# A change to a kernel

A Trainium2 kernel in Tile. Each change is traced through the code before it is run; then its result is given, and at the end why.

## The kernel

This version passes the check below. Parts that the changes do not touch are left out, as marked.

~~~python
from contextlib import ExitStack
import concourse.bass as bass
import concourse.tile as tile
from concourse import mybir
from concourse.masks import make_identity
from concourse._compat import with_exitstack
F32 = mybir.dt.float32
BF16 = mybir.dt.bfloat16
AF = mybir.ActivationFunctionType
ALU = mybir.AluOpType
AX = mybir.AxisListType
HEADS = 8
DH = 64
EPS = 1e-5
FMAX = 3.4028234663852886e38
RND = 12582912.0
GROUP = 4
CAPS = (192,) * 8 + (128,) * 8
F16 = mybir.dt.float16
F8 = mybir.dt.float8e4
def order_batches(ctx, tc, sh, mask, x, context):
    nc = tc.nc
    P = 128
    B, J = mask.shape
    S = x.shape[1]
    NJ = 6
    TJ = J // NJ
    const = sh.const
    sel = ctx.enter_context(tc.tile_pool(name="sel", bufs=1))
    ps = ctx.enter_context(tc.tile_pool(name="ps_sel", bufs=1, space=bass.MemoryType.PSUM))
    m8 = sel.tile([B, J], mask.dtype, name="m8")
    nc.sync.dma_start(m8, mask)
    m = sel.tile([B, J], F16, name="m")
    def numbers(tile, pattern, base, step):
        nc.gpsimd.iota(
            tile, pattern=pattern, base=base, channel_multiplier=step, allow_small_or_imprecise_dtypes=True
        )
    number = sel.tile([B, 1], F32, name="number")
    numbers(number, [[0, 1]], 0, 1)
    across = sel.tile([B, B], F32, name="across")
    numbers(across, [[1, B]], 0, 0)
    number_of = sel.tile([B, P], F16, name="number_of")
    numbers(number_of, [[0, P]], 0, 1)
    spread_no = sel.tile([P, 4, 8], F32, name="spread_no")
    start = sel.tile([P, B], F32, name="start")
    numbers(start, [[-S, B]], 0, 0)
    at = sel.tile([P, 4, 8], F32, name="at_token")
    numbers(at, [[7 * P, 4], [P, 8]], 0, 1)
    def spread(dst, src, first, second):
        by4 = src.rearrange("p (g s) -> p g s", s=4)
        first.tensor_copy(
            dst.rearrange("p g (s two) -> p g s two", two=2), by4.unsqueeze(3).to_broadcast([P, 4, 4, 2])
        )
        first.tensor_copy(dst[96:128, :, 1:2], by4[96:128, :, 1:2])
        first.tensor_copy(dst[64:128, :, 3:4], by4[64:128, :, 2:3])
        second.tensor_copy(dst[32:64, :, 5:6], by4[32:64, :, 3:4])
        second.tensor_copy(dst[64:128, :, 5:6], by4[64:128, :, 3:4])
    sh.place = const.tile([P, 192], BF16, name="place")
    sh.place_f = const.tile([P, 320], BF16, name="place_f")
    spread(spread_no, start, nc.gpsimd, nc.gpsimd)
    nc.gpsimd.tensor_tensor(at, at, spread_no, ALU.add)
    tri = sel.tile([TJ, TJ], BF16, name="tri")
    nc.gpsimd.memset(tri, 1.0)
    nc.gpsimd.affine_select(
        out=tri, in_=tri, compare_op=ALU.is_ge, fill=0.0, base=0, pattern=[[1, TJ]], channel_multiplier=-1
    )
    sh.one = one = const.tile([TJ, TJ], BF16, name="one")
    nc.gpsimd.memset(one, 1.0)
    cap = sel.tile([1, B], F32, name="cap")
    nc.gpsimd.memset(cap[:, :8], CAPS[0] + 0.5)
    nc.gpsimd.memset(cap[:, 8:], CAPS[8] + 0.5)
    kept = sel.tile([B, 1], F32, name="kept_of")
    nc.vector.tensor_reduce(kept, m8, AX.X, ALU.add)
    nc.scalar.copy(m, m8)
    numbers(sh.place, [[1, 192]], 0, 0)
    numbers(sh.place_f[:, :192], [[1, 192]], 0, 0)
    numbers(sh.place_f[:, 192:], [[1, P]], 0, 0)
    key = sel.tile([B, 1], F32, name="key")
    nc.vector.scalar_tensor_tensor(key, kept, float(B), number, ALU.mult, ALU.add)
    diag = sel.tile([B, B], F32, name="diag")
    keyed = nc.vector.tensor_scalar(diag, sh.ident[:B, :B], key, None, ALU.mult).ins
    pk = ps.tile([B, B], F32, name="pk")
    nc.tensor.matmul(pk, lhsT=sh.ones[:B, :B], rhs=diag, start=True, stop=True)
    above = sel.tile([B, B], F32, name="above")
    nc.vector.tensor_scalar(above, pk, key, None, ALU.is_gt)
    rank = sel.tile([B, 1], F32, name="rank")
    nc.vector.tensor_reduce(rank, above, AX.X, ALU.add)
    perm = sel.tile([B, B], F16, name="perm")
    nc.vector.tensor_scalar(perm, across, rank, None, ALU.is_equal)
    kept_bc = sel.tile([B, P], F16, name="kept_bc")
    with tc.issue_after(keyed):
        nc.vector.tensor_scalar(kept_bc, sh.ones[:B, :], kept, None, ALU.mult)
        nc.vector.tensor_copy(sh.ident16, sh.ident)
    po = ps.tile([P, 2, B], F32, name="po")
    nc.tensor.matmul(po[:, 0, :], lhsT=kept_bc, rhs=perm, start=True, stop=True)
    nc.tensor.matmul(po[:, 1, :], lhsT=number_of, rhs=perm, start=True, stop=True)
    pm = ps.tile([P, NJ, B], F32, name="pm")
    for n in range(NJ):
        nc.tensor.matmul(pm[:TJ, n, :], lhsT=m[:, n * TJ : (n + 1) * TJ], rhs=perm, start=True, stop=True)
    mT = sel.tile([TJ, NJ, B], BF16, name="mT")
    nc.scalar.copy(mT, pm[:TJ])
    pc = ps.tile([P, NJ, B], F32, name="pc")
    nc.tensor.matmul(pc[:TJ], lhsT=tri, rhs=mT, start=True, stop=False)
    for k in range(1, NJ):
        nc.tensor.matmul(pc[:TJ, k:, :], lhsT=one, rhs=mT[:, : NJ - k, :], start=False, stop=(k == NJ - 1))
    sh.upto = const.tile([TJ, NJ, B], F32, name="upto")
    nc.scalar.copy(sh.upto, pc[:TJ])
    sh.slots = const.tile([P, 2, B], F32, name="slots")
    nc.vector.tensor_copy(sh.slots, po)
    odd = sel.tile([1, 2, B], F32, name="odd")
    nc.vector.tensor_tensor(odd[:, 0, :], sh.slots[0:1, 0, :], cap, ALU.is_gt)
    nc.vector.tensor_scalar(odd[:, 1, :], sh.slots[0:1, 0, :], 0.5, None, ALU.is_lt)
    odds = sel.tile([1, 1], F32, name="odds")
    nc.vector.tensor_reduce(odds, odd, AX.XY, ALU.add)
    n_odd = const.tile([1, 1], mybir.dt.int32, name="n_odd")
    nc.vector.tensor_copy(n_odd, odds)
    sh.first = const.tile([P, B], F32, name="first")
    nc.scalar.activation(sh.first, sh.slots[:, 1, :], AF.Copy, scale=float(J))
    where = sel.tile([P, 4, 8], F32, name="where")
    spread(where, sh.slots[:, 1, :], nc.vector, nc.gpsimd)
    sh.token = const.tile([P, 4, 8], mybir.dt.int32, name="token")
    nc.vector.scalar_tensor_tensor(
        sh.token.rearrange("p g t -> p (g t)"),
        where.rearrange("p g t -> p (g t)"),
        float(S),
        at.rearrange("p g t -> p (g t)"),
        ALU.mult,
        ALU.add,
    )
    sh.n_odd = nc.values_load(n_odd[0:1, 0:1], min_val=0, max_val=2 * B)
class Shared:
    pass
@with_exitstack
def flamingo_gated_kernel(
    ctx: ExitStack,
    tc: tile.TileContext,
    x: bass.AP,
    context: bass.AP,
    mask: bass.AP,
    g_xattn: bass.AP,
    g_ffn: bass.AP,
    w_q: bass.AP,
    w_k: bass.AP,
    w_v: bass.AP,
    w_o: bass.AP,
    b_o: bass.AP,
    w1: bass.AP,
    b1: bass.AP,
    w2: bass.AP,
    b2: bass.AP,
    out: bass.AP,
):
    nc = tc.nc
    P = 128
    D = x.shape[2]
    C = context.shape[2]
    FF = w1.shape[0]
    ND, NC, NF = D // P, C // P, FF // P
    sh = Shared()
    sh.FF, sh.D = FF, D
    sh.const = const = ctx.enter_context(tc.tile_pool(name="const", bufs=1))
    sh.w1_dram, sh.w2_dram = w1, w2
    sh.ident = const.tile([P, P], F32, name="ident")
    sh.ident16 = const.tile([P, P], BF16, name="ident16")
    sh.ones = const.tile([P, P], F32, name="ones")
    sh.mhalf = const.tile([P, 2], F32, name="mhalf")
    sh.wk = const.tile([P, NC, D], F32, name="wk_sb")
    sh.wv = const.tile([P, NC, D], F32, name="wv_sb")
    sh.wq = const.tile([P, ND, D], F32, name="wq_sb")
    sh.wo = const.tile([P, ND, D], F32, name="wo_sb")
    sh.w1T = const.tile([P, ND, FF], F8, name="w1T")
    sh.w2T = const.tile([P, NF, D], F8, name="w2T")
    sh.bo = const.tile([P, D], F32, name="bo_bc")
    sh.b1 = const.tile([P, FF], F32, name="b1_bc")
    sh.b2 = const.tile([P, D], F32, name="b2_bc")
    sh.tgates = const.tile([P, 2], F32, name="tgates")
    gates = const.tile([P, 2], F32, name="gates")
    nc.gpsimd.memset(sh.ones, 1.0)
    make_identity(nc, sh.ident)
    with ExitStack() as stage:
        order_batches(stage, tc, sh, mask, x, context)
    nc.gpsimd.memset(sh.mhalf, -0.5)
    nc.sync.dma_start(sh.wq, w_q.rearrange("(c p) i -> p c i", p=P))
# ... lines 184 to 187 left out
    nc.scalar.activation(sh.tgates, gates, AF.Tanh)
    def late_loads(crossed):
        nc.sync.dma_start(sh.bo, b_o.partition_broadcast(P))
        nc.sync.dma_start(sh.b2, b2.partition_broadcast(P))
        by = w_o.rearrange("(c p) i -> p c i", p=P)
        if crossed:
            h = P // 2
            nc.sync.dma_start(sh.wo[:, 0:2, :], by[:, 0:2, :])
            nc.sync.dma_start(sh.wo[:h, 2:4, :], by[h:, 2:4, :])
            nc.sync.dma_start(sh.wo[h:, 2:4, :], by[:h, 2:4, :])
        else:
            nc.sync.dma_start(sh.wo, by)
        nc.sync.dma_start(sh.b1, b1.partition_broadcast(P))
    with tc.If(sh.n_odd == 0) as few:
        with ExitStack() as stage:
            compact_path(stage, tc, sh, x, context, out, late_loads)
    with few.Else():
        with ExitStack() as stage:
            late_loads(False)
            dense_path(stage, tc, sh, x, context, mask, out)
def ternary_weights(tc, sh, gen, evict):
    nc = tc.nc
    P = 128
    FF, D = sh.FF, sh.D
    w1, w2, w1T, w2T, ones, ident16, const = sh.w1_dram, sh.w2_dram, sh.w1T, sh.w2T, sh.ones, sh.ident16, sh.const
    inv_sw = []
    with tc.tile_pool(name="prep", bufs=2) as prep:
        NPC = 4
        W = FF * D // P // NPC
        for wi, wsrc in enumerate((w1, w2)):
            raws = []
            sums = const.tile([P, NPC], F32, name=f"wsums_{wi}")
            for k in range(NPC):
                raw = prep.tile([P, W], F32, tag="raw", name=f"raw_{wi}_{k}", bufs=6)
                rows = wsrc.shape[0] // NPC
                nc.sync.dma_start(
                    raw.rearrange("p (a d) -> p a d", d=wsrc.shape[1]),
                    wsrc[k * rows : (k + 1) * rows, :].rearrange("(a p) d -> p a d", p=P),
                )
                nc.vector.tensor_reduce(
                    sums[:, k : k + 1], raw, AX.X, ALU.add, apply_absolute_value=True
                )
                raws.append(raw)
            tot = const.tile([P, 1], F32, name=f"wtot_{wi}")
            nc.vector.tensor_reduce(tot, sums, AX.X, ALU.add)
            pt = gen([P, 1], F32, f"wtotp_{wi}")
            nc.tensor.matmul(pt, lhsT=ones, rhs=tot, start=True, stop=True)
            mean = const.tile([P, 1], F32, name=f"wmean_{wi}")
            nc.vector.tensor_scalar(mean, pt, 1.0 / (FF * D), 1e-5, ALU.mult, ALU.max)
            sw = const.tile([P, 1], F32, name=f"sw_{wi}")
            nc.vector.reciprocal(sw, mean)
            isw = const.tile([P, 1], F32, name=f"isw_{wi}")
            nc.vector.reciprocal(isw, sw)
            inv_sw.append(isw)
            for k in range(NPC):
                raw = raws[k]
                nc.vector.tensor_scalar(raw, raw, sw, -1.0, ALU.mult, ALU.max)
                nc.vector.tensor_scalar(raw, raw, 1.0, RND, ALU.min, ALU.add)
                wq16 = prep.tile([P, W], BF16, tag="wq16", name=f"wq16_{wi}_{k}")
                nc.scalar.activation(wq16, raw, AF.Copy, bias=-RND)
                if wi == 0:
                    for half in range(2):
# ... lines 250 to 257 left out
                        )
                else:
                    for half in range(2):
                        pt = gen([P, 8, P], BF16, f"w2p_{k}_{half}")
# ... lines 262 to 266 left out
def dense_path(ctx, tc, sh, x, context, mask, out):
    nc = tc.nc
    P = 128
    B, S, D = x.shape
    _, J, C = context.shape
    FF = sh.FF
    NQ = 2
    TQ = S // NQ
    NJ = 6
    TJ = J // NJ
    JH = J // 2
    ND = D // P
    NC = C // P
    NF = FF // P
    NP = HEADS // 2
    NB = 512
# ... lines 283 to 286 left out
    pa = ctx.enter_context(tc.tile_pool(name="pa", bufs=1))
    ps_sim = ctx.enter_context(tc.tile_pool(name="ps_sim", bufs=2, space=bass.MemoryType.PSUM))
    ps_gen = ctx.enter_context(tc.tile_pool(name="ps_gen", bufs=3, space=bass.MemoryType.PSUM))
    ps_av = ctx.enter_context(tc.tile_pool(name="ps_av", bufs=1, space=bass.MemoryType.PSUM))
    turn = [0]
    def evict(dst, src):
        turn[0] += 1
        kind = {"saturate": False} if dst.dtype == F8 else {}
        if turn[0] % 2:
            nc.vector.tensor_copy(dst, src, **kind)
        else:
            nc.scalar.copy(dst, src, **kind)
    def gen(shape, dtype, name):
        return ps_gen.tile(shape, dtype, tag="gen", name=name)
    def load_context(b):
        ctx_sb = pa.tile([TJ, NJ, C], F32, tag="ctx", name=f"ctx_{b}")
        nc.sync.dma_start(ctx_sb, context[b].rearrange("(n p) c -> p n c", p=TJ))
        return ctx_sb
    ctx0 = load_context(0)
    live = {}
    def steps_context(b, ctx_sb=None):
        st = live.setdefault(b, {})
        def load():
            st["ctx"] = ctx_sb if ctx_sb is not None else load_context(b)
            st["ctxT"] = pa.tile([P, NC, J], F32, tag="ctxT", name=f"ctxT_{b}")
            st["kT"] = pa.tile([P, NP, J], F32, tag="kv", name=f"kT_{b}", bufs=3)
        def trans(c, h):
            pt = gen([P, JH], F32, f"ctxp_{b}_{c}_{h}")
            for n in range(3):
                nc.tensor.transpose(
                    pt[:, n * TJ : (n + 1) * TJ],
                    st["ctx"][:, 3 * h + n, c * P : (c + 1) * P],
                    ident[:TJ, :TJ],
                )
            evict(st["ctxT"][:, c, h * JH : (h + 1) * JH], pt)
        def keys(p, h):
            pk = gen([P, JH], F32, f"kp_{b}_{p}_{h}")
            for c in range(NC):
                nc.tensor.matmul(
                    pk,
                    lhsT=wk_sb[:, c, p * P : (p + 1) * P],
                    rhs=st["ctxT"][:, c, h * JH : (h + 1) * JH],
                    start=(c == 0),
                    stop=(c == NC - 1),
                )
            evict(st["kT"][:, p, h * JH : (h + 1) * JH], pk)
# ... lines 333 to 336 left out
    def values(b):
        st = live[b]
        v_sb = pa.tile([TJ, NJ, D], F32, tag="kv", name=f"v_{b}", bufs=3)
# ... lines 340 to 355 left out
    pb = ctx.enter_context(tc.tile_pool(name="pb", bufs=1))
    def small(name, n=1):
        return pb.tile([TQ, n], F32, tag=f"s{n}", name=name, bufs=24 if n == 1 else 4)
    def rsqrt_into(dst, src, scale):
        nc.gpsimd.tensor_scalar(dst, src, scale, EPS, ALU.mult, ALU.add)
        nc.gpsimd.tensor_tensor(dst, dst, mhalf[:TQ, 0:1], ALU.pow)
    def layernorm(dst, src, name):
        stats = small(f"bs_{name}", 6)
        nc.vector.bn_stats(stats, src)
        mv = small(f"mv_{name}", 2)
        nc.vector.bn_aggr(mv, stats)
        rstd = small(f"rs_{name}")
        rsqrt_into(rstd, mv[:, 1:2], 1.0)
        nc.vector.tensor_scalar(dst, src, mv[:, 0:1], rstd, ALU.subtract, ALU.mult)
    def row(name):
        return pb.tile([TQ, D], F32, tag="row", name=name, bufs=4)
    def steps_query(b):
        st = live.setdefault(b, {})
        def load():
            st["y"] = []
            for q in range(NQ):
                y = pb.tile([TQ, D], F32, tag="y", name=f"y_{b}_{q}", bufs=2 * GROUP + 2)
                nc.sync.dma_start(y, x[b, q * TQ : (q + 1) * TQ, :])
                st["y"].append(y)
            mb = pb.tile([TQ, J], F32, tag="mask", name=f"mask_{b}", bufs=2)
            nc.gpsimd.dma_start(mb, mask[b].partition_broadcast(TQ))
            nc.gpsimd.tensor_scalar(mb, mb, -1.0, FMAX, ALU.add, ALU.mult)
            st["mask"] = mb
            st["qT"] = pb.tile([P, NP, S], F32, tag="qT", name=f"qT_{b}", bufs=2)
            st["xn"] = []
        def norm(q):
            xn = row(f"xn_{b}_{q}")
            layernorm(xn, st["y"][q], f"x_{b}_{q}")
            st["xn"].append(xn)
        def trans(q):
            if q == 0:
                st["xnT"] = pb.tile([P, ND, S], F32, tag="xnT", name=f"xnT_{b}", bufs=1)
            pt = gen([P, ND, TQ], F32, f"xnp_{b}_{q}")
            for d in range(ND):
                nc.tensor.transpose(
                    pt[:, d, :], st["xn"][q][:, d * P : (d + 1) * P], ident[:TQ, :TQ]
                )
            evict(st["xnT"][:, :, q * TQ : (q + 1) * TQ], pt)
        def query(p):
            pq = gen([P, S], F32, f"qp_{b}_{p}")
            for d in range(ND):
                nc.tensor.matmul(
                    pq,
                    lhsT=wq_sb[:, d, p * P : (p + 1) * P],
                    rhs=st["xnT"][:, d, :],
                    start=(d == 0),
                    stop=(d == ND - 1),
                )
            nc.scalar.mul(st["qT"][:, p, :], pq, DH**-0.5)
# ... lines 410 to 414 left out
    def scores(b, q, p):
        st = live[b]
        sims = [
            ps_sim.tile([TQ, 2, NB], F32, tag="sim", name=f"sim_{b}_{q}_{p}_{j}") for j in range(2)
# ... lines 419 to 428 left out
        if p == 0:
            st["sum", q] = pb.tile([TQ, HEADS], F32, tag="sum", name=f"sum_{b}_{q}", bufs=3)
        probs = []
        for j in range(2):
            pr = pb.tile([TQ, J], F32, tag="p", name=f"p_{b}_{q}_{p}_{j}", bufs=4)
# ... lines 434 to 450 left out
    def weighted(b, q, p, probs):
        st = live[b]
        pT = []
        for g in range(3):
            pt = gen([TJ, 4, TQ], F32, f"ptp_{b}_{q}_{p}_{g}")
            for i in range(4):
                j, n = divmod(4 * g + i, NJ)
                nc.tensor.transpose(
                    pt[:, i, :], probs[j][:, n * TJ : (n + 1) * TJ], ident[:TQ, :TQ]
                )
            t = pb.tile([TJ, 4, TQ], F32, tag="pT", name=f"pT_{b}_{q}_{p}_{g}", bufs=4)
            evict(t, pt)
            pT.append(t)
        if p == 0:
            st["av", q] = ps_av.tile([TQ, D], F32, tag="av", name=f"av_{b}_{q}")
        for j in range(2):
            h = 2 * p + j
            for n in range(NJ):
                g, i = divmod(NJ * j + n, 4)
                nc.tensor.matmul(
                    st["av", q][:, h * DH : (h + 1) * DH],
                    lhsT=pT[g][:, i, :],
                    rhs=st["v"][:, n, h * DH : (h + 1) * DH],
                    start=(n == 0),
                    stop=(n == NJ - 1),
                )
        if p == NP - 1:
            rec = pb.tile([TQ, HEADS], F32, tag="sum", name=f"rec_{b}_{q}", bufs=3)
            nc.vector.reciprocal(rec, st["sum", q])
            xo = row(f"xo_{b}_{q}")
            nc.vector.tensor_tensor(
                xo.rearrange("t (h d) -> t h d", h=HEADS),
                st["av", q].rearrange("t (h d) -> t h d", h=HEADS),
                rec.unsqueeze(2).to_broadcast([TQ, HEADS, DH]),
                ALU.mult,
            )
            st["xo", q] = xo
    def project(b, q):
# ... lines 489 to 494 left out
        xoT = pb.tile([P, ND, TQ], F32, tag="pT", name=f"xoT_{b}_{q}", bufs=4)
# ... lines 496 to 505 left out
    def quant_scales(src, ss, junk, n, isw, name):
# ... lines 507 to 514 left out
        nc.vector.reciprocal(sa, m)
        nc.vector.tensor_scalar(sa, sa, 127.0, None, ALU.mult)
        c = small(f"c_{name}")
        nc.vector.reciprocal(c, sa)
        nc.vector.tensor_scalar(c, c, isw[:TQ], None, ALU.mult)
        return r, sa, c
    def ffn_norm(b, q):
        nm = f"{b}_{q}"
        f = {}
        xn = row(f"fx_{nm}")
        layernorm(xn, live[b]["y"][q], f"f_{nm}")
        xq = pb.tile([TQ, D], BF16, tag="xq", name=f"xq_{nm}", bufs=2)
        r, sa, f["c1"] = quant_scales(xn, small(f"ss1_{nm}"), xq, D, inv_sw[0], f"1_{nm}")
        nc.vector.tensor_scalar(xn, xn, r, sa, ALU.mult, ALU.mult)
        nc.vector.tensor_scalar(xq, xn, RND, -RND, ALU.add, ALU.add)
        f["xq"] = xq
        return f
    def ffn_up(b, q, f):
# ... lines 533 to 536 left out
        xqT = pb.tile([P, ND, TQ], BF16, tag="xqT", name=f"xqT_{nm}", bufs=2)
        evict(xqT, pt)
        h = pa.tile([TQ, FF], F32, tag="kv", name=f"h_{nm}", bufs=3)
        for g in range(FF // (2 * NB)):
            ph = ps_sim.tile([TQ, 2, NB], F32, tag="sim", name=f"hp_{nm}_{g}")
# ... lines 542 to 556 left out
        hq = pb.tile([TQ, FF], BF16, tag="hq", name=f"hq_{nm}", bufs=2)
# ... lines 558 to 562 left out
    def ffn_down(b, q, f):
        nm = f"{b}_{q}"
        hqT = pb.tile([P, NF, TQ], BF16, tag="hqT", name=f"hqT_{nm}", bufs=1)
        for g in range(NF // 8):
            pt = gen([P, 8, TQ], BF16, f"hqp_{nm}_{g}")
            for i in range(8):
                at = (8 * g + i) * P
                nc.tensor.transpose(pt[:, i, :], f["hq"][:, at : at + P], ident16[:TQ, :TQ])
            evict(hqT[:, 8 * g : 8 * g + 8, :], pt)
        po = gen([TQ, D], F32, f"fp_{nm}")
        for k in range(NF):
            nc.tensor.matmul(
                po, lhsT=hqT[:, k, :], rhs=w2T[:, k, :], start=(k == 0), stop=(k == NF - 1)
            )
        o = row(f"fo_{nm}")
        nc.vector.scalar_tensor_tensor(o, po, f["c2"], b2_bc, ALU.mult, ALU.add)
        nc.vector.scalar_tensor_tensor(o, o, tgates[:, 1:2], live[b]["y"][q], ALU.mult, ALU.add)
        nc.sync.dma_start(out[b, q * TQ : (q + 1) * TQ, :], o)
    for step in steps_query(0):
        step()
    NU = NQ * NP
    for g0 in range(0, B, GROUP):
        batches = range(g0, g0 + GROUP)
        units = [(b, q, p) for b in batches for q in range(NQ) for p in range(NP)]
        probs = scores(*units[0])
        todo = []
        late = []
        for i, (b, q, p) in enumerate(units):
            if q == 0 and p == 0:
                if "v" not in live[b]:
                    values(b)
                todo = steps_context(b + 1) + steps_query(b + 1) if b + 1 < B else []
            u = q * NP + p
            n = -(-len(todo) // (NU - u))
            for step in todo[:n]:
                step()
            todo = todo[n:]
            after = scores(*units[i + 1]) if i + 1 < len(units) else None
            while late:
                project(*late.pop())
            weighted(b, q, p, probs)
            if p == NP - 1:
                late.append((b, q))
            probs = after
        while late:
            project(*late.pop())
        tiles = [(b, q) for b in batches for q in range(NQ)]
        f = {0: ffn_norm(*tiles[0])}
        for t in range(len(tiles) + 1):
            if t + 1 < len(tiles):
                f[t + 1] = ffn_norm(*tiles[t + 1])
            if t < len(tiles):
                ffn_up(*tiles[t], f[t])
            if t > 0:
                ffn_down(*tiles[t - 1], f.pop(t - 1))
        for b in batches:
            del live[b]
def compact_path(ctx, tc, sh, x, context, out, late_loads):
    nc = tc.nc
    P = 128
    B, S, D = x.shape
    _, J, C = context.shape
    FF = sh.FF
    NQ = 2
    TQ = S // NQ
    NJ = 6
    TJ = J // NJ
    ND = D // P
    NC = C // P
    NF = FF // P
    NP = HEADS // 2
    NB = 512
    NTOK = B * S // P
    RING = 4 * S
    I32 = mybir.dt.int32
    I16 = mybir.dt.int16
    ident, ident16 = sh.ident, sh.ident16
    w1T, w2T = sh.w1T, sh.w2T
    pa = ctx.enter_context(tc.tile_pool(name="pa", bufs=1))
    ps_sim = ctx.enter_context(tc.tile_pool(name="ps_sim", bufs=2, space=bass.MemoryType.PSUM))
    ps_gen = ctx.enter_context(tc.tile_pool(name="ps_gen", bufs=4, space=bass.MemoryType.PSUM))
    load = {"v": 0.0, "s": 0.0}
    latest = {}
    def evict(dst, src, cols):
        kind = {"saturate": False} if dst.dtype == F8 else {}
        v, s = 80 + 1.2 * cols, 90 + 1.0 * cols
        if load["v"] + v <= load["s"] + s:
            load["v"] += v
            latest["v"] = nc.vector.tensor_copy(dst, src, **kind).ins
        else:
            load["s"] += s
            latest["s"] = nc.scalar.copy(dst, src, **kind).ins
    def gen(shape, dtype, name):
        return ps_gen.tile(shape, dtype, tag="gen", name=name)
    def wide(shape, dtype, name):
        return ps_sim.tile(shape, dtype, tag="sim", name=name)
    def numbers(tile, pattern, base, step):
        nc.gpsimd.iota(
            tile, pattern=pattern, base=base, channel_multiplier=step, allow_small_or_imprecise_dtypes=True
        )
    def pow_half(dst):
        nc.gpsimd.tensor_tensor(dst, dst, sh.mhalf[:, : dst.shape[1]], ALU.pow)
    def small(name, n=2):
        return pa.tile([P, n], F32, tag=f"s{n}", name=name, bufs=24 if n == 2 else 6)
    def token(t):
        return sh.token[:, t // 7, t % 7 : t % 7 + 1]
    x_rows = x.rearrange("b s d -> (b s) d")
    out_rows = out.rearrange("b s d -> (b s) d")
    def fetch_x(dst, t):
        nc.gpsimd.indirect_dma_start(
            out=dst,
            out_offset=None,
            in_=x_rows,
            in_offset=bass.IndirectOffsetOnAxis(ap=token(t), axis=0),
            bounds_check=B * S - 1,
            oob_is_err=False,
        )
    live = [{} for _ in range(B + 1)]
    kctx = context.rearrange("b j c -> (b j) c")
    def rows_of(s, t):
        return min(CAPS[s] - t * P, P)
    def select(s):
        st = live[s]
        cap = CAPS[s]
        nt = 2 if cap > P else 1
        ind = pa.tile([TJ, NJ, 192], BF16, tag="ind", name=f"ind_{s}", bufs=1)
        for n in range(NJ):
            nc.vector.tensor_scalar(ind[:, n, :cap], sh.place[:TJ, :cap], sh.upto[:, n, s : s + 1], None, ALU.is_ge)
        load["v"] += 6 * 170
        pi = gen([P, 2], F32, f"pi_{s}")
        for t in range(nt):
            rows = rows_of(s, t)
            for n in range(NJ):
                nc.tensor.matmul(
                    pi[:rows, t : t + 1],
                    lhsT=ind[:, n, t * P : t * P + rows],
                    rhs=sh.one[:, 0:1],
                    start=(n == 0),
                    stop=(n == NJ - 1),
                )
        keys = pa.tile([P, 2], I32, tag="keys", name=f"keys_{s}", bufs=3)
        for t in range(nt):
            rows = rows_of(s, t)
            nc.vector.tensor_scalar(
                keys[:rows, t : t + 1],
                pi[:rows, t : t + 1],
                float(J - 1),
                sh.first[:rows, s : s + 1],
                ALU.min,
                ALU.add,
            )
        st["keys"] = keys
        mb = pa.tile([TQ, 320], F32, tag="mask", name=f"mask_{s}", bufs=1)
        nm = 320 if nt > 1 else P
        nc.vector.tensor_scalar(
            mb[:, :nm], sh.place_f[:TQ, :nm], sh.slots[:TQ, 0, s : s + 1], -FMAX, ALU.is_ge, ALU.mult
        )
        st["mask"] = mb
    def gather(s):
        st = live[s]
        nt = 2 if CAPS[s] > P else 1
        kept = pa.tile([P, 2, C], F32, tag="ctx", name=f"ctx_{s}", bufs=2)
        for t in range(nt):
            rows = rows_of(s, t)
            nc.gpsimd.indirect_dma_start(
                out=kept[:rows, t, :],
                out_offset=None,
                in_=kctx,
                in_offset=bass.IndirectOffsetOnAxis(ap=st["keys"][:rows, t : t + 1], axis=0),
                bounds_check=B * J - 1,
                oob_is_err=False,
            )
        st["ctx"] = kept
    def context_pieces(s):
        st = live[s]
        cap = CAPS[s]
        nt = 2 if cap > P else 1
        def trans(c0, c1):
            if c0 == 0:
                st["ctxT"] = pa.tile([P, NC, 192], F32, tag="ctxT", name=f"ctxT_{s}", bufs=1)
                st["kT"] = pa.tile([P, NP, 320], F32, tag="kT", name=f"kT_{s}", bufs=2)
                st["v"] = pa.tile([P, D], F32, tag="v", name=f"v_{s}", bufs=2)
            pt = gen([P, c1 - c0, cap], F32, f"ctxp_{s}_{c0}")
            for c in range(c0, c1):
                for t in range(nt):
                    rows = rows_of(s, t)
                    nc.tensor.transpose(
                        pt[:, c - c0, t * P : t * P + rows],
                        st["ctx"][:rows, t, c * P : (c + 1) * P],
                        ident[:rows, :rows],
                    )
            evict(st["ctxT"][:, c0:c1, :cap], pt, (c1 - c0) * cap)
        def keys(p0):
            pk = gen([P, 2, cap], F32, f"kp_{s}_{p0}")
            for p in (p0, p0 + 1):
# ... lines 758 to 768 left out
        def values():
            pv = gen([P, D], F32, f"vp_{s}")
            for c in range(NC):
                nc.tensor.matmul(
                    pv, lhsT=st["ctxT"][:, c, :P], rhs=sh.wv[:, c, :], start=(c == 0), stop=(c == NC - 1)
                )
            evict(st["v"], pv, D)
        def values_rest():
            pv = gen([P, NP, DH], F32, f"vr_{s}")
            for c in range(NC):
                by = sh.wv[:, c, :].rearrange("p (i j d) -> p i j d", j=2, d=DH)
# ... lines 780 to 787 left out
            st["v_rest"] = pa.tile([P, NP, DH], F32, tag="v_rest", name=f"v_rest_{s}", bufs=2)
            evict(st["v_rest"], pv, D // 2)
        pieces = [(0.5 * nt, lambda: trans(0, 2)), (0.3 * nt, lambda: trans(2, 3))]
        pieces += [(0.01 * cap, lambda p=p: keys(p)) for p in (0, 2)]
        pieces.append((1.5, values))
        if nt > 1:
            pieces.append((0.8, values_rest))
        return pieces
    normed = {}
    def fetch(i):
        xp = pa.tile([P, 2, D], F32, tag="x", name=f"x_{i}", bufs=3)
        for k in range(2):
            fetch_x(xp[:, k, :], 2 * i + k)
        normed[i] = xp
    def norm(i, ks=(0, 1)):
        xp = normed[i]
        name = f"x{i}_{ks[0]}"
        part = slice(ks[0], ks[-1] + 1)
        mv = small(f"mv_{name}", 4).rearrange("p (k n) -> p k n", k=2)
        for k in ks:
            st = small(f"bs_{name}_{k}", 6)
            nc.vector.bn_stats(st, xp[:, k, :])
            nc.vector.bn_aggr(mv[:, k, :], st)
            load["v"] += 850
        rstd = small(f"rs_{name}")
        nc.gpsimd.tensor_scalar(rstd[:, part], mv[:, part, 1], 1.0, EPS, ALU.mult, ALU.add)
        pow_half(rstd[:, part])
        less = small(f"ls_{name}")
        nc.gpsimd.tensor_scalar(less[:, part], mv[:, part, 0], -1.0, 0.0, ALU.mult, ALU.add)
        for k in ks:
            nc.gpsimd.tensor_scalar(
                xp[:, k, :], xp[:, k, :], less[:, k : k + 1], rstd[:, k : k + 1], ALU.add, ALU.mult
            )
    def norm_first(k):
        xp = normed[0]
        st = small(f"bs_x0_{k}", 6)
        nc.vector.bn_stats(st, xp[:, k, :])
        mv = small(f"mv_x0_{k}", 4)
        nc.vector.bn_aggr(mv[:, :2], st)
        rstd = small(f"rs_x0_{k}")
        nc.vector.tensor_scalar(rstd[:, :1], mv[:, 1:2], EPS, None, ALU.add)
        power = nc.gpsimd.tensor_tensor(rstd[:, :1], rstd[:, :1], sh.mhalf[:, :1], ALU.pow)
        nc.vector.tensor_scalar(xp[:, k, :], xp[:, k, :], mv[:, 0:1], rstd[:, :1], ALU.subtract, ALU.mult)
        return power.ins
    def slot_xnT(s):
        if "xnT" not in live[s]:
            live[s]["xnT"] = pa.tile([P, ND, S], F32, tag="xnT", name=f"xnT_{s}", bufs=2)
        return live[s]["xnT"]
    def turn(t):
        pt = gen([P, ND, P], F32, f"xnp_{t}")
        for d in range(ND):
            nc.tensor.transpose(pt[:, d, :], normed[t // 2][:, t % 2, d * P : (d + 1) * P], ident)
        a = t * P
# ... lines 841 to 849 left out
    def query_pieces(s):
        st = live[s]
        def query(p):
            if p == 0:
                st["qT"] = pa.tile([P, NP, S], F32, tag="qT", name=f"qT_{s}", bufs=2)
# ... lines 855 to 868 left out
    def tiles_of(s):
        return range(-(-s * S // P), -(-(s + 1) * S // P))
    def norm_pieces(s):
        pieces = []
        for t in tiles_of(s):
            if t % 2 == 0:
                pieces.append((0.0, lambda t=t: norm(t // 2)))
                if t // 2 + 2 < NTOK // 2:
                    pieces.append((0.0, lambda t=t: fetch(t // 2 + 2)))
        return pieces
    UNITS = [(q, u) for u in range(2) for q in range(NQ)]
    def scores(s, n):
# ... lines 881 to 883 left out
        sim = wide([TQ, 2, 2, 256], F32, f"sim_{s}_{n}")
        begin = P if cap > P else 0
        for i in range(2):
            p = 2 * u + i
# ... lines 888 to 895 left out
        probs = pa.tile([TQ, 4, 192], F32, tag="p", name=f"p_{s}_{n}", bufs=3)
        total = small(f"sum_{s}_{n}", 4)
        for i in range(2):
            for j in range(2):
                h = 2 * i + j
                nmax = pa.tile([TQ, 1], F32, tag="nm", name=f"nm_{s}_{n}_{h}", bufs=12)
                nc.vector.tensor_tensor_reduce(
                    out=probs[:, h, :cap],
                    in0=sim[:, j, i, :cap],
                    in1=st["mask"][:, j * begin : j * begin + cap],
                    scale=-(DH**-0.5),
                    scalar=FMAX,
# ... lines 908 to 930 left out
    def turn_probs(s, n):
# ... lines 932 to 935 left out
        if n == 0:
            st["pT"] = pa.tile([P, 12, S], F32, tag="pT", name=f"pT_{s}", bufs=1)
        pt = gen([P, 4, TQ], F32, f"ptp_{s}_{n}")
        for h in range(4):
            c = CAPS[s] - P if h % 2 else 0
            nc.tensor.transpose(pt[:, h, :], probs[:, h, c : c + P], ident[:TQ, :TQ])
        evict(st["pT"][:, 4 * u : 4 * u + 4, cols], pt, 4 * TQ)
        if CAPS[s] > P:
            pt = gen([P, 2, TQ], F32, f"ptr_{s}_{n}")
            for i in range(2):
                c = 2 * i * 192 + P
                nc.tensor.transpose(
                    pt[:, i, :], probs.rearrange("t h k -> t (h k)")[:, c : c + P], ident[:TQ, :TQ]
                )
            evict(st["pT"][:, 8 + 2 * u : 10 + 2 * u, cols], pt, 2 * TQ)
    xoT = pa.tile([P, NP, RING], F32, name="xoT")
    def weighted(s):
        st = live[s]
        rest = CAPS[s] > P
        av = wide([P, 2, NB], F32, f"av_{s}")
        by = av[:, :, : 2 * S].rearrange("p a (i q) -> p a i q", i=2)
        for a in range(2):
            for i in range(2):
                p = 2 * a + i
                for j in range(2):
                    rows = slice((a ^ j) * DH, ((a ^ j) + 1) * DH)
                    nc.tensor.matmul(
                        by[rows, a, i, :],
                        lhsT=st["v"][:, (2 * p + j) * DH : (2 * p + j + 1) * DH],
                        rhs=st["pT"][:, 2 * p + j, :],
                        start=(i == 0),
                        stop=(not rest and i == 1),
                    )
        if rest:
            for i in range(2):
                for a in range(2):
                    p = 2 * a + i
                    for j in range(2):
                        keys = slice(j * DH, (j + 1) * DH)
                        rows = slice((a ^ j) * DH, ((a ^ j) + 1) * DH)
                        nc.tensor.matmul(
                            by[rows, a, i, :],
                            lhsT=st["v_rest"][keys, p, :],
                            rhs=st["pT"][keys, 8 + p, :],
                            start=False,
                            stop=(i == 1),
                        )
        at = (s % 4) * S
        for a in range(2):
            evict(xoT[:, 2 * a : 2 * a + 2, at : at + S], by[:, a], 2 * S)
    def attention_pieces(s):
        a = 4.0 if CAPS[s] > P else 2.6
        t = 0.8 if CAPS[s] > P else 0.5
        c = 1.4 if CAPS[s] > P else 1.0
        def both(n):
            scores(s, n)
            scores(s, n + 1)
        def wait():
            pass
# ... lines 995 to 1002 left out
    def residual(i):
        f = pairs[i] = {}
        f["y"] = y = late["rows"].tile([P, 2, D], F32, tag="y", name=f"y_{i}", bufs=3)
        for k in range(2):
            fetch_x(y[:, k, :], 2 * i + k)
        for k in range(2):
            nc.gpsimd.tensor_tensor(y[:, k, :], y[:, k, :], sh.bo, ALU.add)
    def project(i, k):
        y = pairs[i]["y"]
        at = (2 * i + k) * P % RING
        po = gen([P, D], F32, f"op_{i}_{k}")
        for d in range(ND):
            nc.tensor.matmul(
                po, lhsT=xoT[:, d, at : at + P], rhs=sh.wo[:, d, :], start=(d == 0), stop=(d == ND - 1)
            )
        nc.vector.scalar_tensor_tensor(y[:, k, :], po, sh.tgates[:, 0:1], y[:, k, :], ALU.mult, ALU.add)
        load["v"] += 700
    def quantiser(amax, part, least, name):
        k = small(f"k_{name}")
        nc.vector.tensor_scalar(k[:, part], amax[:, part], least, 1.0 / 127.0, ALU.max, ALU.mult)
        nc.vector.reciprocal(k[:, part], k[:, part])
        load["v"] += 300
        return k
    def unquantiser(amax, r, part, isw, name):
        c = small(f"c_{name}")
        nc.gpsimd.tensor_tensor(c[:, part], amax[:, part], r[:, part], ALU.mult)
        nc.gpsimd.tensor_scalar(c[:, part], c[:, part], 1e-5, None, ALU.max)
        nc.gpsimd.tensor_scalar(c[:, part], c[:, part], isw, None, ALU.mult)
        return c
    def normalise(i, ks=(0, 1)):
# ... lines 1033 to 1035 left out
        part = slice(ks[0], ks[-1] + 1)
        mv = small(f"mv_y{name}", 4).rearrange("p (k n) -> p k n", k=2)
        if ks[0] == 0:
            f["fx"] = late["rows"].tile([P, 2, D], F32, tag="hq", name=f"fx_{i}", bufs=3)
            f["xq"] = pa.tile([P, 2, D], BF16, tag="xq", name=f"xq_{i}", bufs=3)
            f["xqT"] = pa.tile([P, 2 * ND, P], BF16, tag="xq", name=f"xqT_{i}", bufs=3)
        fx, xq, xqT = f["fx"], f["xq"], f["xqT"]
        for k in ks:
            st = small(f"bs_y{name}_{k}", 6)
            nc.vector.bn_stats(st, y[:, k, :])
            nc.vector.bn_aggr(mv[:, k, :], st)
            nc.vector.tensor_scalar(fx[:, k, :], y[:, k, :], mv[:, k, 0:1], None, ALU.subtract)
        amax = small(f"a1_{name}")
        nc.vector.tensor_reduce(amax[:, part], fx[:, part, :], AX.X, ALU.max, apply_absolute_value=True)
        scale = quantiser(amax, part, 1e-5 * EPS, f"1_{name}")
        for k in ks:
            nc.vector.tensor_scalar(xq.bitcast(I16)[:, k, :], fx[:, k, :], scale[:, k : k + 1], None, ALU.mult)
        nc.vector.tensor_copy(xq[:, part, :], xq.bitcast(I16)[:, part, :])
        nc.sync.dma_start_transpose(
# ... lines 1055 to 1064 left out
    def up(i, k, g):
        f = pairs[i]
        if g == 0:
            f["h", k] = pa.tile([P, FF], F32, tag="h", name=f"h_{i}_{k}", bufs=2)
# ... lines 1069 to 1085 left out
    def gelu(i, ks=(0, 1)):
# ... lines 1087 to 1093 left out
        for k in ks:
# ... lines 1095 to 1097 left out
            hq = late["rows"].tile([P, FF], BF16, tag="hq", name=f"hq_{i}_{k}", bufs=3)
            nc.vector.tensor_scalar(hq.bitcast(I16), h, scale[:, k : k + 1], None, ALU.mult)
            nc.vector.tensor_copy(hq, hq.bitcast(I16))
            f["hqT", k] = hqT = late["rows"].tile([P, NF, P], BF16, tag="hqT", name=f"hqT_{i}_{k}", bufs=2)
# ... lines 1102 to 1130 left out
    NPAIR = NTOK // 2
    def up_pieces(i):
        p = []
        for k in range(2):
            p += [(1.8, lambda g=g, k=k: up(i, k, g)) for g in range(2)]
            p.append((0.0, lambda k=k: gelu(i, (k,))))
        return p
    def down_pieces(i):
        return [(3.5, lambda k=k: down(i, k)) for k in range(2)]
    def project_pieces(i):
        p = [(1.8, lambda k=k: project(i, k)) for k in range(2)]
        return p + [(0.0, lambda: normalise(i))]
    W = 1024
    NPC = FF * D // P // W
    sh.isw = [None, None]
    raws = {}
    weight_sums = []
    def load_weights(wi, c):
        raws[wi, c] = raw = late["raw"].tile([P, W], F32, tag="raw", name=f"raw_{wi}_{c}", bufs=NPC)
        if wi == 0 and c == 0:
            nc.scalar.copy(raw[0:1, 0:1], live[0]["ctx"][0:1, 0, 0:1])
        if wi == 0:
            return nc.sync.dma_start(
                raw.rearrange("p (a d) -> p a d", d=D),
                sh.w1_dram[c * 2 * P : (c + 1) * 2 * P, :].rearrange("(a p) d -> p a d", p=P),
            ).ins
        at = c % 2 * W
        return nc.sync.dma_start(raw, sh.w2_dram[c // 2 * P : (c // 2 + 1) * P, at : at + W]).ins
    def sum_weights(wi, c):
        if c == 0:
            weight_sums.append(pa.tile([P, NPC], F32, name=f"wsums_{wi}"))
        if c == 1:
            late["junk"] = pa.tile([P, FF], F32, tag="h", name=f"junk_{wi}", bufs=2)
        raw = raws[wi, c]
        if c % (2 + 2 * wi) == 0:
            nc.vector.tensor_reduce(
                weight_sums[wi][:, c : c + 1], raw, AX.X, ALU.add, apply_absolute_value=True
            )
        else:
            nc.scalar.activation(late["junk"][:, :W], raw, AF.Abs, accum_out=weight_sums[wi][:, c : c + 1])
    weight_scale = [None, None]
    def scale_weights(wi):
        tot = small(f"wtot_{wi}")
# ... lines 1174 to 1178 left out
        sw = pa.tile([P, 1], F32, name=f"sw_{wi}")
        nc.vector.reciprocal(sw, mean[:, 0:1])
        isw = pa.tile([P, 1], F32, name=f"isw_{wi}")
        nc.vector.reciprocal(isw, sw)
        if wi == 0:
            nc.vector.tensor_scalar(isw, isw, 1.0 / 127.0, None, ALU.mult)
        else:
            nc.vector.tensor_scalar(isw, isw, sh.tgates[:, 1:2], 1.0 / 127.0, ALU.mult, ALU.mult)
        weight_scale[wi] = sw
        sh.isw[wi] = isw
    quantised = {}
    def round_weights(wi, c):
        raw = raws.pop((wi, c))
        quantised[wi, c] = w16 = pa.tile([P, W], BF16, tag="xq", name=f"w16_{wi}_{c}", bufs=3)
        nc.vector.tensor_scalar(raw.bitcast(I32), raw, weight_scale[wi], None, ALU.mult)
        nc.vector.tensor_scalar(w16, raw.bitcast(I32), 1.0, -1.0, ALU.min, ALU.max)
        load["v"] += 1400
    def turn_weights(wi, c):
        w16 = quantised.pop((wi, c))
        pt = gen([P, 8, P], BF16, f"wp_{wi}_{c}")
        if wi == 0:
# ... lines 1200 to 1203 left out
            evict(w1T[:, :, c * 2 * P : (c + 1) * 2 * P], pt.rearrange("p (d a) f -> p d (a f)", d=ND), 8 * P)
        else:
            for f in range(8):
                nc.tensor.transpose(pt[:, f, :], w16[:, f * P : (f + 1) * P], ident16)
# ... lines 1208 to 1237 left out
    def weave(a, b):
        outl = []
        ia = ib = 0
        while ia < len(a) or ib < len(b):
            if ib >= len(b) or (ia < len(a) and ia * len(b) <= ib * len(a)):
                outl.append(a[ia])
                ia += 1
            else:
                outl.append(b[ib])
                ib += 1
        return outl
    fetch(0)
    select(0)
    gather(0)
    select(1)
    norm_first(0)
    with tc.issue_after(norm_first(1)):
        fetch(1)
        gather(1)
        fetch(2)
    late["stage"] = ExitStack()
    late["raw"] = late["stage"].enter_context(tc.tile_pool(name="raw", bufs=1))
    with tc.issue_after(load_weights(0, 0)):
        for c in range(1, NPC):
            load_weights(0, c)
    queries, keys_values = query_pieces(0), context_pieces(0)
    for _, piece in keys_values[:2] + queries[:2]:
        piece()
    for _, piece in queries[2:3] + keys_values[2:3]:
        piece()
    with ExitStack() as behind:
        for instruction in latest.values():
            behind.enter_context(tc.issue_after(instruction))
        scores(0, 0)
        scores(0, 1)
        for _, piece in queries[3:] + keys_values[3:]:
# ... lines 1274 to 1277 left out
        for _, piece in norm_pieces(1):
            piece()
        select(2)
        held = [sh.wo[0:1, 0, 0:1], sh.wo[0:1, 2, 0:1], sh.wo[P // 2 : P // 2 + 1, 2, 0:1]]
        for dst in held + [sh.bo[0:1, 0:1], sh.b1[0:1, 0:1], sh.b2[0:1, 0:1]]:
            nc.scalar.copy(dst, weight_sums[0][0:1, NPC - 1 : NPC])
    late_loads(True)
    projected = raised = lowered = 0
    for s in range(B):
        other = norm_pieces(s + 2) if s + 2 < B else []
        if s + 2 < B:
            other.append((0.0, lambda s=s: gather(s + 2)))
        if s + 3 < B:
            other.append((0.0, lambda s=s: select(s + 3)))
        if s + 1 < B:
            other += weave(context_pieces(s + 1), query_pieces(s + 1))
        flow = []
        if s < 2:
            flow = weight_pieces(s)
        else:
            complete = 256 * (projected + 1) <= S * s
            if projected == 0:
                nc.gpsimd.tensor_scalar(sh.bo, sh.bo, sh.tgates[:, 0:1], None, ALU.mult)
                nc.gpsimd.tensor_scalar(sh.b2, sh.b2, sh.tgates[:, 1:2], None, ALU.mult)
            if complete:
                flow.append((0.0, lambda i=projected: residual(i)))
            if raised < projected:
                flow += up_pieces(raised)
# ... lines 1306 to 1313 left out
        if s == 1:
            late["stage"].close()
            late["rows"] = ctx.enter_context(tc.tile_pool(name="rows", bufs=1))
        if s + 1 < B:
# ... lines 1318 to 1325 left out
    for _, piece in up_pieces(i - 1):
        piece()
    for _, piece in weave(up_pieces(i), downs[:2]) + downs[2:]:
        piece()
_INS = [
# ... lines 1331 to 1334 left out
_OUTS = [((16, 224, 512), "float32")]
def kernel(**inputs):
    import numpy as _np
    import concourse.bacc as _bacc
    import concourse.tile as _tile
    from concourse import mybir as _mybir
    from concourse.bass_utils import run_bass_kernel_spmd as _run
    nc = _bacc.Bacc("TRN2", target_bir_lowering=False, num_devices=1)
    arrays, args = {}, []
    for name in _INS:
        a = _np.ascontiguousarray(inputs[name])
        arrays[f"in_{name}_dram"] = a
        args.append(nc.dram_tensor(f"in_{name}_dram", a.shape, _mybir.dt.from_np(a.dtype), kind="ExternalInput").ap())
    for i, (shape, dtype) in enumerate(_OUTS):
        dt = _mybir.dt.from_np(_np.dtype(dtype))
        args.append(nc.dram_tensor(f"out_{i}_dram", shape, dt, kind="ExternalOutput").ap())
    with _tile.TileContext(nc) as tc:
        flamingo_gated_kernel(tc, *args)
    r = _run(nc, [arrays], core_ids=[0])
# ... lines 1354 to 1356 left out
~~~

## The check

Each version is built for the chip and then run in the instruction-level simulator with its race detector on. The run must end, and the outputs must be finite and agree with the reference within bounds. A version can fail by a data race, a semaphore race, a deadlock, NaN or inf, wrong values, a read of memory that it has not written, or a refusal by the build. The simulator fills memory that was never written with NaN and refuses most reads of bytes that still belong to an earlier tile. Tile gives a tile its slot at its first write; tiles of one tag take their slots in the order in which the code first writes them, while other ready work may be reordered; a deadlock over slots is found when the kernel is built. The race detector takes semaphore waits and drains, with what follows from them, as order. Queue order serves between TensorE's matmuls and transposes, except in the row-tile case below; on another engine it does not order a compute instruction's write after an earlier compute instruction's read, whatever the distance. It also counts as data races, when nothing orders them, two engines on one PSUM bank and 32-partition quadrant, reads included; two matmuls from different row tiles of one tiling mode into one bank and quadrant; and two Pool instructions in which different Q7 cores both read or both write the same 16 partitions, the cores being counted from each operand's start partition. A wait on an engine's compute instruction covers its earlier compute instructions. Most reads of SBUF or PSUM bytes last written under another tensor's name are refused, padding included.

## Change 1, to the kernel above

~~~diff
--- before.py
+++ after.py
@@ -14,7 +14,7 @@
 EPS = 1e-5
 FMAX = 3.4028234663852886e38
 RND = 12582912.0
-GROUP = 4
+GROUP = 2
 CAPS = (192,) * 8 + (128,) * 8
 F16 = mybir.dt.float16
 F8 = mybir.dt.float8e4
@@ -127,7 +127,7 @@
         ALU.mult,
         ALU.add,
     )
-    sh.n_odd = nc.values_load(n_odd[0:1, 0:1], min_val=0, max_val=2 * B)
+    sh.n_odd = n_odd
 class Shared:
     pass
 @with_exitstack
@@ -198,9 +198,14 @@
         else:
             nc.sync.dma_start(sh.wo, by)
         nc.sync.dma_start(sh.b1, b1.partition_broadcast(P))
-    with tc.If(sh.n_odd == 0) as few:
+    stages = []
+    compact = compact_path(ctx, tc, sh, x, context, out, late_loads, stages)
+    next(compact)
+    n_odd = nc.values_load(sh.n_odd[0:1, 0:1], min_val=0, max_val=2 * x.shape[0])
+    with tc.If(n_odd == 0) as few:
         with ExitStack() as stage:
-            compact_path(stage, tc, sh, x, context, out, late_loads)
+            stages.append(stage)
+            next(compact, None)
     with few.Else():
         with ExitStack() as stage:
             late_loads(False)
@@ -617,7 +622,7 @@
                 ffn_down(*tiles[t - 1], f.pop(t - 1))
         for b in batches:
             del live[b]
-def compact_path(ctx, tc, sh, x, context, out, late_loads):
+def compact_path(ctx, tc, sh, x, context, out, late_loads, stages):
     nc = tc.nc
     P = 128
     B, S, D = x.shape
@@ -638,9 +643,9 @@
     I16 = mybir.dt.int16
     ident, ident16 = sh.ident, sh.ident16
     w1T, w2T = sh.w1T, sh.w2T
-    pa = ctx.enter_context(tc.tile_pool(name="pa", bufs=1))
-    ps_sim = ctx.enter_context(tc.tile_pool(name="ps_sim", bufs=2, space=bass.MemoryType.PSUM))
-    ps_gen = ctx.enter_context(tc.tile_pool(name="ps_gen", bufs=4, space=bass.MemoryType.PSUM))
+    pr = ctx.enter_context(tc.tile_pool(name="pr", bufs=1))
+    first = ExitStack()
+    ps_gen = first.enter_context(tc.tile_pool(name="ps_first", bufs=2, space=bass.MemoryType.PSUM))
     load = {"v": 0.0, "s": 0.0}
     latest = {}
     def evict(dst, src, cols):
@@ -663,7 +668,7 @@
     def pow_half(dst):
         nc.gpsimd.tensor_tensor(dst, dst, sh.mhalf[:, : dst.shape[1]], ALU.pow)
     def small(name, n=2):
-        return pa.tile([P, n], F32, tag=f"s{n}", name=name, bufs=24 if n == 2 else 6)
+        return pr.tile([P, n], F32, tag=f"s{n}", name=name, bufs=24 if n == 2 else 6)
     def token(t):
         return sh.token[:, t // 7, t % 7 : t % 7 + 1]
     x_rows = x.rearrange("b s d -> (b s) d")
@@ -685,7 +690,7 @@
         st = live[s]
         cap = CAPS[s]
         nt = 2 if cap > P else 1
-        ind = pa.tile([TJ, NJ, 192], BF16, tag="ind", name=f"ind_{s}", bufs=1)
+        ind = pr.tile([TJ, NJ, 192], BF16, tag="ind", name=f"ind_{s}", bufs=1)
         for n in range(NJ):
             nc.vector.tensor_scalar(ind[:, n, :cap], sh.place[:TJ, :cap], sh.upto[:, n, s : s + 1], None, ALU.is_ge)
         load["v"] += 6 * 170
@@ -700,7 +705,7 @@
                     start=(n == 0),
                     stop=(n == NJ - 1),
                 )
-        keys = pa.tile([P, 2], I32, tag="keys", name=f"keys_{s}", bufs=3)
+        keys = pr.tile([P, 2], I32, tag="keys", name=f"keys_{s}", bufs=3)
         for t in range(nt):
             rows = rows_of(s, t)
             nc.vector.tensor_scalar(
@@ -712,7 +717,7 @@
                 ALU.add,
             )
         st["keys"] = keys
-        mb = pa.tile([TQ, 320], F32, tag="mask", name=f"mask_{s}", bufs=1)
+        mb = pr.tile([TQ, 320], F32, tag="mask", name=f"mask_{s}", bufs=1)
         nm = 320 if nt > 1 else P
         nc.vector.tensor_scalar(
             mb[:, :nm], sh.place_f[:TQ, :nm], sh.slots[:TQ, 0, s : s + 1], -FMAX, ALU.is_ge, ALU.mult
@@ -721,7 +726,7 @@
     def gather(s):
         st = live[s]
         nt = 2 if CAPS[s] > P else 1
-        kept = pa.tile([P, 2, C], F32, tag="ctx", name=f"ctx_{s}", bufs=2)
+        kept = pr.tile([P, 2, C], F32, tag="ctx", name=f"ctx_{s}", bufs=2)
         for t in range(nt):
             rows = rows_of(s, t)
             nc.gpsimd.indirect_dma_start(
@@ -795,7 +800,7 @@
         return pieces
     normed = {}
     def fetch(i):
-        xp = pa.tile([P, 2, D], F32, tag="x", name=f"x_{i}", bufs=3)
+        xp = pr.tile([P, 2, D], F32, tag="x", name=f"x_{i}", bufs=3)
         for k in range(2):
             fetch_x(xp[:, k, :], 2 * i + k)
         normed[i] = xp
@@ -827,8 +832,8 @@
         rstd = small(f"rs_x0_{k}")
         nc.vector.tensor_scalar(rstd[:, :1], mv[:, 1:2], EPS, None, ALU.add)
         power = nc.gpsimd.tensor_tensor(rstd[:, :1], rstd[:, :1], sh.mhalf[:, :1], ALU.pow)
-        nc.vector.tensor_scalar(xp[:, k, :], xp[:, k, :], mv[:, 0:1], rstd[:, :1], ALU.subtract, ALU.mult)
-        return power.ins
+        last = nc.vector.tensor_scalar(xp[:, k, :], xp[:, k, :], mv[:, 0:1], rstd[:, :1], ALU.subtract, ALU.mult)
+        return power.ins, last.ins
     def slot_xnT(s):
         if "xnT" not in live[s]:
             live[s]["xnT"] = pa.tile([P, ND, S], F32, tag="xnT", name=f"xnT_{s}", bufs=2)
@@ -948,7 +953,6 @@
                     pt[:, i, :], probs.rearrange("t h k -> t (h k)")[:, c : c + P], ident[:TQ, :TQ]
                 )
             evict(st["pT"][:, 8 + 2 * u : 10 + 2 * u, cols], pt, 2 * TQ)
-    xoT = pa.tile([P, NP, RING], F32, name="xoT")
     def weighted(s):
         st = live[s]
         rest = CAPS[s] > P
@@ -1250,8 +1254,17 @@
     select(0)
     gather(0)
     select(1)
-    norm_first(0)
-    with tc.issue_after(norm_first(1)):
+    _, normed_first = norm_first(0)
+    with tc.issue_after(normed_first):
+        norm_first(1)
+    first.close()
+    yield
+    ctx = stages[0]
+    pa = ctx.enter_context(tc.tile_pool(name="pa", bufs=1))
+    ps_sim = ctx.enter_context(tc.tile_pool(name="ps_sim", bufs=2, space=bass.MemoryType.PSUM))
+    ps_gen = ctx.enter_context(tc.tile_pool(name="ps_gen", bufs=4, space=bass.MemoryType.PSUM))
+    xoT = pa.tile([P, NP, RING], F32, name="xoT")
+    with ExitStack():
         fetch(1)
         gather(1)
         fetch(2)
~~~

### Trace

1. The hunks, in order.
 - `GROUP = 2`: the dense path's `y` tag goes from 10 slots to 6, and `batches` and `units` get shorter.
 - `sh.n_odd = n_odd`: the register load leaves `order_batches`; the int32 const tile is kept instead.
 - Main body: `compact_path` becomes a generator. `next(compact)` runs before `values_load` and before `tc.If`; the second `next` runs inside the branch.
 - Signature: a `stages` argument is added.
 - Pools: `pr` (SBUF, opened on the kernel's `ctx`) and `ps_first` (PSUM, 2 bufs, tag `gen`) replace `pa`, `ps_sim` and `ps_gen` at the start.
 - `small`, `ind`, `keys`, `mask`, `ctx` and `x` move from `pa` to `pr` with unchanged bufs: 24 or 6, 1, 3, 1, 2, 3.
 - `norm_first` returns two instructions.
 - `xoT` is allocated later.
 - Tail: `norm_first(1)` follows `norm_first(0)` by an `issue_after`; then `first.close()`, `yield`, and the pools `pa`, `ps_sim`, `ps_gen`. `fetch(1)`, `gather(1)` and `fetch(2)` run inside the branch under an empty `ExitStack`.

2. `GROUP = 2`. Do six `y` slots suffice? Group 0 holds batches 0 and 1, which is 4 tiles. During batch 1 `steps_query(2)` loads 2 more, 6 in all. In `ffn_down` the last readers of batches 0 and 1 run before group 1's units call `steps_query(3)`. Batch 2's tiles stay live and four slots are free. The last group (14, 15) prefetches nothing, since `b + 1 < B` fails at 15. The formula `2 * GROUP + 2` closes this.

3. Python names. `gen` reads `ps_gen` from the enclosing scope, so before the yield it finds the `ps_first` pool and afterwards the new one. `small`, `select`, `gather` and `fetch` use `pr`, which exists. No printed call made before the yield reads `pa` or `xoT`. `late` is set in a left-out line; its first printed use by a call is `late["stage"] = ExitStack()`, after the yield. `stages.append(stage)` precedes the second `next`, so `stages[0]` exists. `next(compact, None)` absorbs the generator's end. These close.

4. PSUM. `ps_sel` is closed when `order_batches` ends. `ps_first` takes two banks, for `pi_0` and `pi_1`, and is closed before the yield. Compact then needs 2 x 2 + 4 = 8 banks; dense needs 2 x 2 + 3 + 1 = 8. Both fit because `first.close()` comes before either. The readers of `pi_0` and `pi_1` are the `keys` writes, all traced before the close.

5. `n_odd`. It is written by `nc.vector.tensor_copy(n_odd, odds)` in the const pool and read by `values_load` from that same tile. Const stays open, so the bytes keep their name. Closed.

6. SBUF. `pr` now also lives under the dense branch. With D = 512, C = 384: `x` 3 x 4096 = 12288, `ctx` 2 x 3072 = 6144, `ind` 2304, `mask` 1280, and about 1.2 KiB of small tiles, so roughly 23 KB. The smaller GROUP gives back 4 x 2048 = 8192. J is not printed and several dense allocations are left out, so the total cannot be formed, and no failure can be claimed here.

7. What runs before the `tc.If`: `fetch(0)`, `select(0)`, `gather(0)`, `select(1)`, `norm_first(0)`, `norm_first(1)`. Slots per tag in that part:
 - `x`: only `x_0`, of 3.
 - `ctx`: only `ctx_0`, of 2.
 - `keys`: `keys_0` and `keys_1`, of 3.
 - `ind`, one slot: `ind_0` is read by `select(0)`'s matmuls, which are in the same part. `ind_1` then takes the slot. Closes.
 - `s2`, `s4`, `s6`: two tiles each at most. Closes.
 - `mask`, one slot: `mask_0` and `mask_1` are both written in this part.

8. Who reads `mask_0`? `select(0)` ends with `st["mask"] = mb`, where `st` is `live[0]`. The printed reader is in `scores`: `in1=st["mask"][:, j * begin : j * begin + cap]`. The line of `scores` that sets `st` is left out; elsewhere the pattern is `st = live[s]`, and no other printed line reads the mask. The first call is `scores(0, 0)`, then `scores(0, 1)`, both after the yield and so inside the branch. Units 2 and 3 of slot 0 come later still, in the attention pieces. Hence `mask_0` is released only by instructions inside the `tc.If`.

9. Who needs the slot? `select(1)` reaches `mb = pr.tile([TQ, 320], F32, tag="mask", name="mask_1", bufs=1)` and then `nc.vector.tensor_scalar(mb[:, :nm], ...)`. That write is `mask_1`'s first, so it takes the slot there, and it needs `mask_0` released. It was traced before the `values_load` and the `tc.If`.

10. Can the scheduler step around this, as it could before the change? Previously `select(1)`'s mask write and `scores(0, n)` sat in one block. The write could be held while other ready work, the scores of slot 0 included, went ahead; then `mask_0` was released. After the change the writer is outside the conditional and the releasing readers inside it. An `If` is scheduled as one discrete unit whose instructions do not interleave with those outside. So `mask_1`'s write must come either before the unit or after it.
 - Before: it waits for `mask_0`, whose readers have not been issued.
 - After: slot 1's scores, inside the unit, read `mask_1`, so the unit needs the write first.
 Each placement closes a cycle.

11. Could `mask_0` be freed early because the dense branch never reads it? A release depends on all accessors of the tile, and compact's scores are accessors traced in the program. Could one slot hold both? No: `bufs=1` with one shared tag gives one slot, and the two tiles have different names and contents (`sh.slots[:TQ, 0, s : s + 1]` for s = 0 and 1). The wait stands.

12. `issue_after(normed_first)`. Does it add another cycle? `normed_first` is slot 0's final VectorE scale, and `norm_first(1)`'s VectorE instructions queue behind it. That scale waits for GpSimd's power on `rstd`, which depends on `norm_first(0)`'s earlier steps and on the `sh.mhalf` memset, which is earlier still. The power of `norm_first(1)` is on another engine and waits for its own VectorE add. No cycle.

13. Legality of the new pieces: the moved operands keep their engines and memories; GpSimd still touches only SBUF in `norm_first`. `fetch(1)` and `fetch(2)` take the second and third `x` slots inside the branch; `gather(1)` takes the second `ctx` slot and reads `keys_1`, written before the branch. These close.

14. Weighing. The PSUM budget, the names, `y` rotation and `n_odd` all close; the SBUF sum stays open. The one-slot `mask` tag is the definite fault: `mask_1` is written before the conditional and its slot is freed only inside it. That holds on every schedule and does not depend on which branch the data takes, so the build should meet it as a deadlock over slots.

Verdict before the run: it deadlocks (chance of passing: 6 in 100).

### Result

The version deadlocked.

~~~text
DeadlockException: Deadlock detected!
Tile mask_1_252 (needed by I-253, InstTensorScalarPtr from kernel.py::722) is waiting for a slot of tag 'mask' of pool 'pr' (bufs=1); all of that tag's slots are held by mask_0_220.
If the tiles on a line above must be live at the same time, raise bufs= for their tag or give some of them another tag.
  line 1364, in kernel: with _tile.TileContext(nc) as tc:
~~~

## Trying a fix

Steps 8 to 10 found it: `mask_1_252`, needed by I-253 at line 722, waits for the one `pr` slot of `mask` held by `mask_0_220`. The repair must write `mask_1` inside the branch; a second slot would cost 1280 bytes per partition in both branches.

~~~diff
--- before.py
+++ after.py
@@ -718,4 +718,9 @@
             )
         st["keys"] = keys
+        if s != 1:
+            cover(s)
+    def cover(s):
+        st = live[s]
+        nt = 2 if CAPS[s] > P else 1
         mb = pr.tile([TQ, 320], F32, tag="mask", name=f"mask_{s}", bufs=1)
         nm = 320 if nt > 1 else P
@@ -1266,4 +1271,5 @@
     xoT = pa.tile([P, NP, RING], F32, name="xoT")
     with ExitStack():
+        cover(1)
         fetch(1)
         gather(1)
~~~

`mask_0` is then the only mask written before the conditional. `cover(1)` and the scores that release `mask_0` share the branch's block, as they shared one block before the change, and the order `mask_0`, `mask_1`, `mask_2` stays. The patch adds no bytes and no banks. What remains is the SBUF total of the dense branch beside `pr`, which step 6 left open, and any second fault at the branch boundary that the deadlock hid. Chance of passing: 80 in 100.

The patched version deadlocked.

~~~text
DeadlockException: Deadlock detected!
Tile mask_1_294 (needed by I-295, InstTensorScalarPtr from kernel.py::727) is waiting for a slot of tag 'mask' of pool 'pr' (bufs=1); all of that tag's slots are held by mask_0_220.
Tile x_4_555 (needed by I-558, InstDMACopy from kernel.py::677) is waiting for a slot of tag 'x' of pool 'pr' (bufs=3); all of that tag's slots are held by x_0_190, x_2_310, x_3_497.
Tile ctx_3_973 (needed by I-976, InstDMACopy from kernel.py::737) is waiting for a slot of tag 'ctx' of pool 'pr' (bufs=2); all of that tag's slots are held by ctx_0_222, ctx_2_562.
Tile sim_1_2_1105 (needed by I-1106, InstMatmult from kernel.py::899) is waiting for a slot of tag 'sim' of pool 'ps_sim' (bufs=2); all of that tag's slots are held by sim_1_0_908, sim_1_1_930.
[cut]
~~~

### A second try, on top of the first

The first cause fell short. I-295 is now inside the branch, yet `mask_1_294` still waits for `mask_0_220`. The lines for tags `x` and `ctx` show why: `x_0_190` and `ctx_0_222` are still held, while `x_1` and `ctx_1`, first written inside, have been freed. A tile written before the conditional and read in it thus keeps its slot until the whole conditional ends. Tag `mask` has one slot, so slot 1's scores never get a mask, and `sim_1_2_1105` waits behind `sim_1_0_908` and `sim_1_1_930`. Tags `x` and `ctx` still have two slots and one to rotate. The rest is cut. The line that moved `mask` to `pr` is the fault; `mask_0` must be born inside, in `pa`. A second `pr` slot would add 1280 bytes.

~~~diff
--- before.py
+++ after.py
@@ -718,10 +718,10 @@
             )
         st["keys"] = keys
-        if s != 1:
+        if s > 1:
             cover(s)
     def cover(s):
         st = live[s]
         nt = 2 if CAPS[s] > P else 1
-        mb = pr.tile([TQ, 320], F32, tag="mask", name=f"mask_{s}", bufs=1)
+        mb = pa.tile([TQ, 320], F32, tag="mask", name=f"mask_{s}", bufs=1)
         nm = 320 if nt > 1 else P
         nc.vector.tensor_scalar(
@@ -1271,4 +1271,5 @@
     xoT = pa.tile([P, NP, RING], F32, name="xoT")
     with ExitStack():
+        cover(0)
         cover(1)
         fetch(1)
~~~

Every mask is now written and read inside the branch, so the one slot rotates as before the change. The compact total is unchanged and the dense one falls by 1280 bytes. The risk is the slots still pinned: `x_0` leaves two, `ctx_0` one, and `keys_1` two. Each next tile there waits only for readers of older tiles, which needs no later one in the printed code. Left-out issue edges and the dense branch's SBUF total remain open. Chance of passing: 77 in 100.

The patched version passed the check.

The run confirms that rotating `mask` inside the branch cures the fault, and that enough slots remain beside the pinned ones; it did not run on a chip. The patch gives up hoisting both mask writes. `x_0`, `ctx_0` and `keys_1` still cross the boundary and leave their tags fewer slots to rotate. Two words "must" are too strong. "The repair must write `mask_1` inside the branch" names a step that was neither enough nor, for the slots, needed: with both masks written outside, three slots, or separate memory for those two, would end the wait for a slot, if SBUF had room for them. A second slot alone would not, since both would be pinned and `mask_2` would have none. For "`mask_0` must be born inside, in `pa`" separate outside memory would also do, and a mask born inside would rotate in `pr` as well. The fault is thus the hoisted first write and not the line that names the pool; the choice of `pa` only spares the dense branch the 1280 bytes. The first try's "the scores that release `mask_0`" is false too, as its run shows: they do not free its slot within the branch.

## Why change 1 failed

Two rules decide the case. Tile schedules an `If` as one unit, not interleaved with outside work. The first try's run bears out the second: a tile first written before the conditional and read inside it gives its slot to no tile of the same tag inside. So a tag whose tiles cross the boundary, and of which other tiles are first written inside, needs, besides the slots of the crossing tiles, at least one that rotates inside. `mask` had none, while `x` and `ctx` had some left.

The original kernel also traced `select(1)` before `scores(0, 0)` with one slot. Both masks were born in the same branch as their readers, so slot 0's ready scores could be scheduled ahead of the second mask's write and free the slot within the unit.

The repair cures this by writing both masks inside the branch, there in its `pa`. The two mask writes leave the hoisted part; the rest of `select(0)` and `select(1)` stays in it.

On a chip. The build stops while the instructions are being ordered, so no program exists and nothing reaches a chip.

The trace in hindsight. The forecast was right. Steps 8 to 10 decided it: reader inside the unit, writer outside, one slot. They did not reach the further point that moving the writer inside alone leaves the slot held. Step 14's "its slot is freed only inside it", and step 8 where it has instructions inside the branch release `mask_0`, are false in this: the slot is not freed to a tile inside at all. Step 13 closes `x` and `ctx` by counting slots, without seeing that `x_0` and `ctx_0` stay pinned through the branch; enough slots remained in the patched version.

Step 2 is false in "The last group (14, 15) prefetches nothing": at batch 14, `b + 1 < B` is 15 < 16, so batch 15 is loaded, and only batch 15 prefetches nothing. The group then has 4 `y` tiles, so its finding on 6 slots stands. Step 8 partly rests on left-out lines, and said so for `st`. Step 12 misnames `normed_first`: it is the scale of token tile 0, and slot 0's 224 tokens reach into tile 1, which `norm_first(1)` scales. Its finding of no cycle stands, since the patched version keeps that edge and builds. Step 6's total for the failing version stays open; the patched version, with 1280 bytes per partition less in `pr`, fits.

To carry over. When code is hoisted out of a `tc.If`, check every tag for tiles first written outside and read inside: each keeps its slot throughout the conditional. Tiles of that tag written inside need at least one further slot, and one written outside needs a slot that no such tile holds.
